# A change to a kernel

A Trainium2 kernel in raw Bass. Each change is traced through the code before it is run; then its result is given, and at the end why.

## The inputs

From the reference program:

~~~python
kernel_name = 'mk_adaln_d1_jaxref_r4_a2eb44'
~~~

The reference program's inputs, by name, type and shape:

~~~text
L0_attn_x: float32 [8, 1024, 256]
L0_attn_wq: float32 [256, 256]
L0_attn_aq: float32 [16, 256]
L0_attn_bq: float32 [256, 16]
L0_attn_wk: float32 [256, 256]
L0_attn_ak: float32 [16, 256]
L0_attn_bk: float32 [256, 16]
L0_attn_wv: float32 [256, 256]
L0_attn_av: float32 [16, 256]
L0_attn_bv: float32 [256, 16]
L0_attn_wo: float32 [256, 256]
L0_attn_ao: float32 [16, 256]
L0_attn_bo: float32 [256, 16]
L0_ffn_Wg: float32 [4, 256]
L0_ffn_bg: float32 [4]
L0_ffn_Wi: float32 [1024, 256]
L0_ffn_Wo: float32 [256, 1024]
L0_ffn_A: float32 [4, 4, 256]
L0_ffn_B: float32 [4, 1024, 4]
L0_c: float32 [8, 256]
L0_wmod: float32 [256, 1536]
~~~

## The kernel

This version passes the check below. Parts that the changes do not touch are left out, as marked.

~~~python
from contextlib import ExitStack
import concourse.bass as bass
from concourse import mybir
F32 = mybir.dt.float32
BF16 = mybir.dt.bfloat16
I32 = mybir.dt.int32
ALU = mybir.AluOpType
ACT = mybir.ActivationFunctionType
AX = mybir.AxisListType
P = 128
DH = 16
HG = 4
SPLIT = 6
Q_PARTS = (0, 0, 1, 1, 0, 2)
K_PARTS = (0, 1, 0, 1, 2, 0)
KS = SPLIT * DH
BIG = -3.0e38
LN_EPS = 1e-5
RSQRT_SEED = float(0x5F3759DF)
GATE_MIN = 0.25
DENSE = frozenset("su t1 pj vp ct op t2 rt rx mt rb fa wa ce nm".split())
GOES_ON = {"fa": "fb", "wa": "w"}
def attention_units():
    return [(c, kt) for c in range(2) for kt in range(4 * (c + 1))]
UNITS = attention_units()
NU = len(UNITS)
GROUPS = 4
MAX_BANKS = 3
SCORE_BANKS = 2
NM_UNIT = NU - 3
HALF_READ = (7, NU - 1)
VG_UNIT = 8
V_FREE = (GROUPS - 2) * NU + VG_UNIT + 1
V_NEEDED = (GROUPS - 1) * NU + VG_UNIT
def max_steps():
    steps = []
    for qt in range(8):
        if qt >= 4:
            steps += [(h, 1, qt, 0) for h in range(HG)]
        heads = {0: [4], 1: [2, 2] if qt < 4 else [2, 1, 1]}.get(qt % 4, [1] * HG)
        steps += [(sum(heads[:i]), n, qt, qt // 4) for i, n in enumerate(heads)]
    assert len(steps) % MAX_BANKS == 0
    return steps
def unit_queries(c, kt):
    q0 = max(kt * P, c * 512)
    return q0, (c + 1) * 512 - q0
def score_steps(slot, c, kt):
    n = unit_queries(c, kt)[1]
    heads = {128: 4, 256: 2}.get(n, 1)
    return [("qk", slot, c, kt, h, heads) for h in range(0, HG, heads)]
def max_keys(qt, chunk):
    return min((qt + 1) * P - chunk * 512, 512)
def pe_cost(step):
    if step[0] == "mx":
        _, _, _, heads, qt, chunk = step
        return (max_keys(qt, chunk) + P * (qt // 4 == chunk)) * heads / 2.4
    return {"ct": 300, "op": 1750, "t1": 300, "t2": 300, "rt": 1000, "rx": 200, "mt": 500, "rb": 300,
            "pj": 1750, "vp": 1750, "fa": 1950, "fb": 250, "wa": 1750, "w": 1750, "ce": 450, "nm": 850}.get(step[0], 0)
def body_plan(pre, post, lead):
    queue = []
    def put(unit, *steps):
        queue.extend((unit, (s,)) for s in steps)
    early = [("pj", w, ot, half) for ot in range(2) for half in range(2) for w in "qk"]
    early.insert(4, ("ps", 0))
    late = [("vp", i) for i in range(4)]
    if post:
        put(1, ("ce", GROUPS - 1, 1))
    if pre:
        put(0, ("ls1",))
    if post:
        put(1, *[("ct", i) for i in range(4)])
    if pre:
        put(1, ("ln1",))
    if post:
        put(2, *[("op", i) for i in range(4)])
    if pre:
        put(3, *[("t1", i) for i in range(4)], ("xin",))
        put(4, *early[:5])
    if post:
        put(9, ("ls2",), ("ln2",))
# ... lines 81 to 94 left out
    elif pre:
        put(V_FREE, *late)
    unit_cost = [8 * 512 / 2.4 if kt < 4 * c else 8 * (512 - 128 * (kt % 4)) / 2.4 for c, kt in UNITS]
    row_maxima = [3, 4, 4, 4, 4, 5, 5, 5, 5, 0, 0, 0]
    parts_left = pre
    fixed = 8 * pe_cost(("ce",)) + 4 * pe_cost(("nm",))
    total = GROUPS * (sum(unit_cost) + sum(pe_cost(("mx", 0, *s)) for s in max_steps())) + fixed
    total += sum(pe_cost(s) for _, q in queue for s in q)
    spent = 0.0
# ... lines 104 to 106 left out
    for u in range(GROUPS * NU):
# ... lines 108 to 113 left out
        if k in (5, 1) and u > 1:
            pinned.append(("ce", g, 0) if k == 5 else ("ce", g - 1, 1))
        fillers = []
        first = sum(row_maxima[:k])
        mx = [("mx", (g + 1) % 2, *s) for s in max_steps()[first:first + row_maxima[k]]] if more else []
# ... lines 119 to 154 left out
def relus_covered(steps):
    steps = list(steps)
    for i in range(len(steps) - 1):
        if steps[i][0] == steps[i + 1][0] == "fb":
            near = [j for j in range(i + 2, len(steps)) if steps[j][0] in ("mx", "qk")]
            if near:
                steps.insert(i + 1, steps.pop(near[0]))
    return steps
def hidden_quads(half):
    return [(("fa", half, ft), ("fa", half, ft + 1), ("fb", half, ft), ("fb", half, ft + 1))
            for ft in range(0, 8, 2)]
# ... lines 166 to 173 left out
    mx = [("mx", 0, *s) for s in max_steps()]
# ... lines 175 to 177 left out
    plan += [("ms",), ("ps", 1), ("nm", 0)] + score_steps(0, *UNITS[0])
    return plan
def epilogue_plan():
    plan = [("xl",), ("ce", GROUPS - 1, 1)] + [("ct", i) for i in range(4)] + [("op", i) for i in range(4)]
    plan += [("ls2",), ("ln2",)] + [("t2", i) for i in range(4)] + [("rt",), ("rx",), ("ro",)]
    plan += [("mt", v) for v in range(2)] + [("rb", half) for half in range(2)]
    for half in range(2):
        for quad in hidden_quads(half):
            plan += quad
        plan += [s for t in range(4) for s in (("wa", half, t), ("w", half, t))]
    return plan
N_PROJECTION_SETUP = 9
N_SETUP = 19
# ... lines 191 to 222 left out
def walk(eng, batches, run, late=None):
    counts = {}
    bank_next = [0]
    def phase(plan, it):
        steps, bank_next[0] = with_banks(plan, bank_next[0])
        held_back = []
        for s, bank in steps:
            def done(name, now=dict(counts)):
                return now.get(name, 0)
            if held_back and s[0] not in ("mx", "pv", "qk"):
                run(*held_back.pop())
            if s[0] == late:
                held_back.append((s, done, it, bank))
            else:
                run(s, done, it, bank)
                if held_back and s[0] == "mx":
                    run(*held_back.pop())
            for n in tallied(s, bank):
                counts[n] = counts.get(n, 0) + 1
    phase(prologue_plan(), -1)
    phase(body_plan(pre=True, post=False, lead=True), 0)
    for it in range(1, batches - 1):
        phase(body_plan(pre=True, post=True, lead=True), it)
    phase(body_plan(pre=False, post=True, lead=False), batches - 1)
    phase(epilogue_plan(), batches)
def after(eng, sem, value):
    if value > 0:
        eng.wait_ge(sem, value)
def adaln_block(nc, x, wq, aq, bq, wk, ak, bk, wv, av, bv, wo, ao, bo, Wg, bg, Wi, Wo, A, Bm, c, wmod, out):
    NB, S, D = x.shape
    R = aq.shape[0]
    F = Wi.shape[0]
    E, RK, _ = A.shape
    T = S // P
    KC = D // P
    FT = F // P
    HB = S // 2
    LORA_SCALE = 1.0 / R
    SCORE_SCALE = float(DH) ** -0.5
    assert (S, D, R, F, E * RK, NB) == (1024, 256, DH, 1024, DH, 8)
    x_t = x.rearrange("b (t p) d -> b p t d", p=P)
    out_t = out.rearrange("b (t p) d -> b t p d", p=P)
    with ExitStack() as ctx:
        def sb(name, shape, dt=F32):
            return ctx.enter_context(nc.sbuf_tensor(name, shape, dt))
        def sem(name):
            return ctx.enter_context(nc.semaphore(name))
        ident = sb("ident", [P, P])
        ident_b = sb("ident_b", [P, P], BF16)
        causal_b = sb("causal_b", [P, P], BF16)
        w_t = sb("w_t", [P, 4, KC, D])
        wi_t = sb("wi_t", [P, KC, F])
        wo_t = sb("wo_t", [P, FT, D])
        rout_t = sb("rout_t", [P, KC, 32])
        b_stack = sb("b_stack", [P, F], BF16)
        bg_b = sb("bg_b", [P, E])
        prio = sb("prio", [P, T, E])
        mod_t = sb("mod_t", [P, NB, 8])
        mod1 = sb("mod1", [P, 4])
        mod2 = sb("mod2", [P, 4])
        gates_b = sb("gates_b", [P, 2 * D])
        xin = sb("xin", [P, T, D])
        x1 = sb("x1", [P, T, D])
        h_t = sb("h_t", [P, KC, S])
        ctx_n = sb("ctx_n", [P, T, D])
        c_t = sb("c_t", [P, KC, S])
        v_st = sb("v_st", [P, T, D])
        v_g = sb("v_g", [P, 2, T, HG, 32])
        q_part = sb("q_part", [P, 2, 3, S], BF16)
        k_part = sb("k_part", [P, 2, 3, S], BF16)
        rest = sb("rest", [P, 2, HB])
        q_st = sb("q_st", [P, 2, HG, S], BF16)
        k_st = sb("k_st", [P, 2, HG, S], BF16)
        probs = sb("probs", [P, 2, HG, HB])
        o_sb = sb("o_sb", [P, 2, HB])
        hid = sb("hid", [P, FT, HB])
        second = sb("second", [P, 2, HB])
        ob = sb("ob", [P, 2, D])
        ratio_b = sb("ratio_b", [P, 2, HB])
        low_st = sb("low_st", [P, 2, S], BF16)
        low_w = sb("low_w", [P, 2, T, SPLIT, DH], BF16)
        rout_sb = sb("rout_sb", [P, D])
        m_row = sb("m_row", [8, S], BF16)
        negm = sb("negm", [P, T, HG])
        negm_left = sb("negm_left", [P, T - 4, HG])
        m_w = sb("m_w", [P, T, HG, 2], BF16)
        rsum = sb("rsum", [P, 4, HG])
        stats = sb("stats", [P, T, 6])
        fence = sb("fence", [P, 4])
# ... lines 312 to 343 left out
        st = ctx.enter_context(nc.psum_tensor("st", [P, SCORE_BANKS, HB], F32))
        ov = ctx.enter_context(nc.psum_tensor("ov", [P, HB], F32))
        mxs = ctx.enter_context(nc.psum_tensor("mxs", [P, MAX_BANKS, HB], F32))
        dense = ctx.enter_context(nc.psum_tensor("dense", [P, 2, HB], F32))
        def dense_bank(bank):
            db = dense[:, bank or 0, :]
            return db, db.bitcast(BF16)
        of_group = [s[2:5] for u in UNITS for s in score_steps(0, *u)]
        assert len(of_group) % SCORE_BANKS == 0
        def score_bank(ch, kt, h0):
            return of_group.index((ch, kt, h0)) % SCORE_BANKS
        def evacuated(eng, done):
            for i in range(2):
                after(eng, dense_free[i], done(f"bank{i}"))
        q_d, k_d = (nc.dram_tensor(f"{w}_parts_scratch", [2, P, 3, S], BF16, kind="Internal").ap() for w in "qk")
        gates_d = nc.dram_tensor("gates_scratch", [NB, 2 * D], F32, kind="Internal").ap()
# ... lines 360 to 363 left out
        expert_in = sem("expert_in")
        zeroed = sem("zeroed")
        consts_ready = sem("consts_ready")
        ones_ready = sem("ones_ready")
        gates_out = sem("gates_out")
        setup_chain = sem("setup_chain")
        cond_exp = sem("cond_exp")
        xin_in = sem("xin_in")
        x1_in = sem("x1_in")
        gates_in = sem("gates_in")
        norm1_ready = sem("norm1_ready")
        norm2_ready = sem("norm2_ready")
        norm_chain = sem("norm_chain")
        dense_full = sem("dense_full")
        dense_free = [sem(f"dense_free{i}") for i in range(2)]
        base_full = sem("base_full")
        relu_done = sem("relu_done")
        part1_ready = sem("part1_ready")
        rest_ready = sem("rest_ready")
        part2_ready = sem("part2_ready")
        part3_ready = sem("part3_ready")
        stack_in = [[sem(f"stack_in{s}{half}") for half in range(2)] for s in range(2)]
        parts_out = [sem(f"parts_out{i}") for i in range(2)]
        max_full = sem("max_full")
        max_free = sem("max_free")
        negm_split = sem("negm_split")
        negm_ready = sem("negm_ready")
        negm_hi = sem("negm_hi")
        m_row_in = sem("m_row_in")
        scores_ready = sem("scores_ready")
        exp_done = sem("exp_done")
        fenced = sem("fenced")
        masked = sem("masked")
        vg_ready = sem("vg_ready")
        pv_done = sem("pv_done")
        ov_free = sem("ov_free")
        rsum_ready = sem("rsum_ready")
        x1_ready = sem("x1_ready")
        route_chain = sem("route_chain")
        route_diff = sem("route_diff")
        route_exp = sem("route_exp")
        route_ready = sem("route_ready")
        hid_ready = sem("hid_ready")
        out_scaled = sem("out_scaled")
        out_ready = sem("out_ready")
        out_done = [sem(f"out_done{i}") for i in range(2)]
        WNAMES = "qkvo"
        NORM_LINKS = 2 * T + 1 + 2 + 3 * 3
        ROUTE_LINKS = 23
        block = ctx.enter_context(nc.Block())
        @block.sync
        def _(sp):
            sp.dma_start(c_raw[0:NB, :], c).then_inc(cond_in, 16)
            sp.dma_start(wmod_sb, wmod.rearrange("(k p) n -> p k n", p=P)).then_inc(wmod_in, 16)
            sp.dma_start(xin[:, :, :], x_t[0]).then_inc(xin_in, 16)
            sp.wait_ge(zeroed, 2)
            for m, (w, a, b) in enumerate(((wq, aq, bq), (wk, ak, bk), (wv, av, bv), (wo, ao, bo))):
                sp.dma_start(w_raw[:, m], w.rearrange("(t p) d -> p t d", p=P)).then_inc(projections_in, 16)
# ... lines 422 to 431 left out
            def run(step, done, it, bank):
                kind, *a = step
                db, db_b = dense_bank(bank)
                if kind == "xin":
                    after(sp, dense_full, done("full"))
                    sp.dma_start(xin[:, :, :], x_t[(it + 2) % NB]).then_inc(xin_in, 16)
                elif kind == "xl":
# ... lines 439 to 442 left out
                elif kind == "ps":
                    ot = a[0]
                    sp.wait_ge(part3_ready, done("pj"))
                    for s in range(2):
                        for half in range(2):
                            after(sp, stack_in[s][half], done(f"rs{s}{half}") * (2 * SPLIT * 16))
                    for dst, src in ((q_d, q_part), (k_d, k_part)):
                        sp.dma_start(dst[ot], src[:, ot, :, :]).then_inc(parts_out[ot], 16)
                elif kind == "rs":
                    slot, half, g = a
                    ot, lower = divmod(g, 2)
                    after(sp, scores_ready, done("qk"))
                    sp.wait_ge(parts_out[ot], done(f"ps{ot}") * (2 * 16))
                    rows = slice(lower * HG * DH, (lower + 1) * HG * DH)
                    cols = slice(half * HB, (half + 1) * HB)
                    for s in range(SPLIT):
                        for dst, src, part in ((q_st, q_d, Q_PARTS[s]), (k_st, k_d, K_PARTS[s])):
                            heads = src[ot, rows, part, cols].rearrange("(j d) n -> d j n", j=HG)
                            sp.dma_start(dst[s * DH:(s + 1) * DH, slot, :, cols],
                                         heads).then_inc(stack_in[slot][half], 16)
                elif kind == "nm":
                    sp.wait_ge(dense_free[bank], done(f"bank{bank}") + 1)
                    for j in range(HG):
                        sp.dma_start(q_st[KS:KS + 2, a[0], j, :], m_row[2 * j:2 * j + 2, :]).then_inc(m_row_in, 16)
                elif kind == "w":
                    half, t = a
                    sp.wait_ge(out_ready, done("w") + 2)
                    sp.dma_start(out_t[it - 1, 4 * half + t], ob[:, t % 2, :]).then_inc(out_done[t % 2], 16)
            walk(sp, NB, run)
            for s in out_done:
                sp.wait_ge(s, 16 * (NB * T // 2 + 1))
        @block.gpsimd
        def _(pool):
            nc.gpsimd.memset(fence[:, 0:3], 0.0).then_inc(consts_ready, 1)
            nc.gpsimd.memset(a_pad, 0.0).then_inc(zeroed, 1)
            nc.gpsimd.memset(r_raw[0:32, :], 0.0).then_inc(zeroed, 1)
            nc.gpsimd.memset(bt_pad, 0.0).then_inc(zeroed, 1)
            nc.gpsimd.memset(ident[:, :], 0.0).then_inc(zeroed, 1)
            nc.gpsimd.memset(causal_b[:, :], 0.0).then_inc(zeroed, 1)
            pool.wait_ge(zeroed, 5)
            nc.gpsimd.affine_select(out=ident[:, :], in_=ident[:, :], compare_op=ALU.not_equal, fill=1.0,
                                    base=0, pattern=[[-1, P]], channel_multiplier=1).then_inc(zeroed, 1)
            pool.wait_ge(zeroed, 6)
            nc.gpsimd.tensor_copy(ident_b[:, :], ident[:, :]).then_inc(consts_ready, 1)
            nc.gpsimd.affine_select(out=causal_b[:, :], in_=causal_b[:, :], compare_op=ALU.is_ge, fill=BIG,
                                    base=0, pattern=[[-1, P]], channel_multiplier=1).then_inc(consts_ready, 1)
            nc.gpsimd.memset(v_g[:, :, :, :, :], 0.0).then_inc(zeroed, 1)
            pool.wait_ge(zeroed, 7)
            nc.gpsimd.memset(v_g[:, :, :, :, DH:DH + 1], 1.0).then_inc(consts_ready, 1)
            for e in range(E):
                nc.gpsimd.memset(prio[:, :, e:e + 1], float(E - e)).then_inc(consts_ready, 1)
            pool.wait_ge(consts_ready, 8)
            nc.gpsimd.memset(k_st[KS:KS + 2, :, :, :], 1.0).then_inc(ones_ready, 1)
            pool.wait_ge(ones_ready, 1)
            for i in range(2):
                nc.gpsimd.memset(ob[:, i, :], 0.0).then_inc(out_done[i], 16)
            nc.gpsimd.memset(fence[:, 0:1], 0.0).then_inc(out_ready, 1)
            def run(step, done, it, bank):
                kind, *a = step
                if kind == "qk":
                    slot, ch, kt, h0, heads = a
                    if kt // 4 == ch and h0 + heads == HG:
                        par = UNITS.index((ch, kt)) % 2
                        pool.wait_ge(exp_done, done("qk") + 1)
                        after(pool, fenced, done("qk diagonal"))
                        nc.gpsimd.tensor_tensor(fence[:, 0:1], fence[:, 1:2], fence[:, 2:3],
                                                ALU.mult).then_inc(fenced, 1)
                        tri = probs[:, par, :, 0:P]
                        nc.gpsimd.affine_select(
                            out=tri, in_=tri, compare_op=ALU.is_ge, fill=0.0, base=0,
                            pattern=[[0, HG], [1, P]], channel_multiplier=-1).then_inc(masked, 1)
                elif kind == "pj":
                    which, ot, half = a
                    dst = (q_part if which == "q" else k_part)[:, ot, :, half * HB:(half + 1) * HB]
                    par = 0 if which == "q" else 1
                    pool.wait_ge(part2_ready, done("pj") + 1)
                    nc.gpsimd.tensor_tensor(dst[:, 2, :], rest[:, par, :], dst[:, 1, :],
                                            ALU.subtract).then_inc(part3_ready, 1)
                elif kind == "fb":
                    half, ft = a
                    pool.wait_ge(dense_free[bank], done(f"bank{bank}"))
                    nc.gpsimd.tensor_tensor(hid[:, ft, :], hid[:, ft, :], second[:, ft % 2, :],
                                            ALU.add).then_inc(hid_ready, 1)
                elif kind == "w":
                    half, t = a
                    pool.wait_ge(dense_free[bank], done(f"bank{bank}"))
                    nc.gpsimd.tensor_tensor(ob[:, t % 2, :], ob[:, t % 2, :], x1[:, 4 * half + t, :],
                                            ALU.add).then_inc(out_ready, 1)
            walk(pool, NB, run)
        @block.tensor
        def _(pe):
            def setup(i, db, db_b):
                if i == 0:
                    pe.wait_ge(consts_ready, 8)
                    pe.wait_ge(setup_chain, 3)
                    for k in range(KC):
                        last = nc.tensor.transpose(db[:, k * NB:(k + 1) * NB], c_sil[0:NB, k * P:(k + 1) * P],
                                                   ident[0:NB, 0:NB])
                elif i == 1:
                    pe.wait_ge(wmod_in, 16)
                    for n, piece in enumerate((0, 1, 2, 3, 6, 7, 8, 9)):
                        for k in range(KC):
                            last = nc.tensor.matmul(db[:, n * NB:(n + 1) * NB],
                                                    wmod_sb[:, k, piece * P:(piece + 1) * P], cond_t[:, k, :],
                                                    start=(k == 0), stop=(k == KC - 1))
# ... lines 548 to 553 left out
                elif i <= 4:
                    pe.wait_ge(projections_in, 12 * 16)
                    for n in range(2):
                        for t in range(KC):
                            last = nc.tensor.matmul(db[0:R, n * D + t * P:n * D + (t + 1) * P],
                                                    b_raw[:, 2 * (i - 3) + n, t, :], ident[:, :],
                                                    start=True, stop=True)
                elif i <= 8:
                    m = i - 5
                    for k in range(KC):
                        for t in range(KC):
                            o = db[:, k * D + t * P:k * D + (t + 1) * P]
                            nc.tensor.matmul(o, w_raw[:, m, t, k * P:(k + 1) * P], ident[:, :],
                                             start=True, stop=False)
                            last = nc.tensor.matmul(o, a_pad[:, m, k * P:(k + 1) * P],
                                                    bt_pad[:, m, t * P:(t + 1) * P], start=False, stop=True)
                elif i <= 12:
                    pe.wait_ge(ffn_in, 4 * 16)
                    pe.wait_ge(ones_ready, 1)
                    k, half = divmod(i - 9, 2)
                    for t in range(4):
                        last = nc.tensor.transpose(db[:, t * P:(t + 1) * P],
                                                   wi_raw[:, 4 * half + t, k * P:(k + 1) * P], ident[:, :])
                elif i <= 16:
                    for n in range(2):
                        for t in range(KC):
                            ft = 2 * (i - 13) + n
                            last = nc.tensor.transpose(db[:, n * D + t * P:n * D + (t + 1) * P],
                                                       wo_raw[:, t, ft * P:(ft + 1) * P], ident[:, :])
                elif i == 17:
                    pe.wait_ge(expert_in, 16 * (1 + E))
                    for k in range(KC):
                        last = nc.tensor.transpose(db[:, k * 32:(k + 1) * 32], r_raw[0:32, k * P:(k + 1) * P],
                                                   ident[0:32, 0:32])
                elif i == 18:
                    pe.wait_ge(setup_chain, 17)
                    for t in range(FT):
                        last = nc.tensor.transpose(db_b[0:KS, t * P:(t + 1) * P],
                                                   eb_w[:, t].rearrange("p s n -> p (s n)"), ident_b[:, :])
                return last
            def turned(db, f):
                for t in range(4):
                    last = nc.tensor.transpose(db[:, t * P:(t + 1) * P], f(t), ident[:, :])
                return last
            def run(step, done, it, bank):
                kind, *a = step
                db, db_b = dense_bank(bank)
                if kind == "mx":
                    slot, h0, heads, qt, chunk = a
                    n = max_keys(qt, chunk)
                    k0 = chunk * HB
                    bank_m = max_steps().index(tuple(a[1:])) % MAX_BANKS
                    after(pe, max_free, done("mx") - MAX_BANKS + 1)
                    for part in range(1 + qt // 4):
                        pe.wait_ge(stack_in[slot][part], done(f"rs{slot}{part}") * (2 * SPLIT * 16))
                    for j in range(heads):
                        last = nc.tensor.matmul(mxs[:, bank_m, j * n:(j + 1) * n],
                                                q_st[0:KS, slot, h0 + j, qt * P:(qt + 1) * P],
                                                k_st[0:KS, slot, h0 + j, k0:k0 + n], start=True, stop=True)
                        if qt // 4 == chunk:
                            last = nc.tensor.matmul(mxs[:, bank_m, (j + 1) * n - P:(j + 1) * n], ident_b[:, :],
                                                    causal_b[:, :], start=False, stop=True, skip_group_check=True)
                    last.then_inc(max_full, 1)
                elif kind == "qk":
                    slot, ch, kt, h0, heads = a
                    q0, n = unit_queries(ch, kt)
                    if (ch, kt, h0) == (*UNITS[0], 0):
                        pe.wait_ge(m_row_in, done("nm") * (HG * 16))
                    after(pe, exp_done, done("qk") - SCORE_BANKS + 1)
                    for j in range(heads):
                        last = nc.tensor.matmul(st[:, score_bank(ch, kt, h0), j * n:(j + 1) * n],
                                                k_st[0:KS + 2, slot, h0 + j, kt * P:(kt + 1) * P],
                                                q_st[0:KS + 2, slot, h0 + j, q0:q0 + n], start=True, stop=True)
                    last.then_inc(scores_ready, 1)
                elif kind == "pv":
                    slot, ch, kt = a
                    q0, n = unit_queries(ch, kt)
                    par = UNITS.index((ch, kt)) % 2
                    if kt == 0:
                        after(pe, ov_free, done("ov"))
                        pe.wait_ge(vg_ready, done("vg"))
                    pe.wait_ge(exp_done, done("scored") + len(score_steps(slot, ch, kt)))
                    if kt // 4 == ch:
                        pe.wait_ge(masked, done("pv diagonal") + 1)
                    for j in range(HG):
                        last = nc.tensor.matmul(ov[32 * j:32 * j + 32, HB - n:HB], v_g[:, slot, kt, j, :],
                                                probs[:, par, j, 0:n],
                                                start=(kt == 0), stop=(kt == 4 * ch + 3))
                    last.then_inc(pv_done, 1)
                elif kind == "fb":
                    half, ft = a
                    pe.wait_ge(relu_done, done("fb") + 1)
                    nc.tensor.matmul(db[:, :], b_stack[0:KS, ft * P:(ft + 1) * P],
                                     low_st[0:KS, 1, half * HB:(half + 1) * HB], start=False, stop=True,
                                     skip_group_check=True).then_inc(dense_full, 1)
                elif kind == "w":
                    half, t = a
                    for ft in range(FT // 2, FT):
                        if t == 0 and ft in (FT // 2, FT - 2):
                            pe.wait_ge(hid_ready, done("fb") - (2 if ft < FT - 2 else 0))
                        last = nc.tensor.matmul(db[:, 0:D], hid[:, ft, t * P:(t + 1) * P], wo_t[:, ft, :],
                                                start=False, stop=(ft == FT - 1))
                    last.then_inc(dense_full, 1)
                elif kind in DENSE:
                    if step[0:2] in (("su", 1), ("su", 5), ("ct", 0), ("op", 0)) or kind in ("rt", "rx") or step in (
                            ("pj", "q", 0, 0), ("fa", 0, 0)):
                        evacuated(pe, done)
                    else:
                        after(pe, dense_free[bank], done(f"bank{bank}"))
                    if kind == "su":
# ... lines 664 to 686 left out
                    elif kind == "nm":
                        pe.wait_ge(negm_split, done("ms"))
                        for t in range(T):
                            last = nc.tensor.transpose(db_b[0:2 * HG, t * P:(t + 1) * P],
# ... lines 691 to 734 left out
        def _(act):
            def setup(i, db, db_b, done):
                if i == 0:
                    act.wait_ge(cond_in, 16)
                    nc.scalar.activation(c_sig[0:NB, :], c_raw[0:NB, :], ACT.Exp, scale=-1.0).then_inc(cond_exp, 1)
                act.wait_ge(dense_full, done("full") + 1)
                if i == 0:
                    return nc.scalar.copy(cond_t, db[:, 0:KC * NB].rearrange("p (k b) -> p k b", k=KC))
# ... lines 743 to 762 left out
            def run(step, done, it, bank):
                kind, *a = step
                db, db_b = dense_bank(bank)
                if kind == "qk":
# ... lines 767 to 772 left out
                    nc.scalar.activation(probs[:, par, h0:h0 + heads, 0:n],
                                         st[:, score_bank(ch, kt, h0), 0:heads * n].rearrange("p (j q) -> p j q", q=n),
                                         ACT.Exp, scale=SCORE_SCALE).then_inc(exp_done, 1)
                    return
                if kind == "ov":
# ... lines 778 to 792 left out
                if kind == "fa":
# ... lines 794 to 796 left out
                    return
                act.wait_ge(dense_full, done("full") + 1)
                if kind in ("t1", "t2"):
                    k, half = divmod(a[0], 2)
                    dst, mod = (h_t, mod1) if kind == "t1" else (c_t, mod2)
                    nc.scalar.activation(dst[:, k, half * HB:(half + 1) * HB], db[:, :], ACT.Identity,
                                         scale=mod[:, 2 + k:3 + k], bias=mod[:, k:k + 1]).then_inc(dense_free[bank], 1)
                elif kind == "pj":
                    which, ot, half = a
# ... lines 806 to 808 left out
                    after(act, parts_out[ot], done(f"ps{ot}") * (2 * 16))
                    nc.scalar.copy(dst[:, 0, :], db[:, :]).then_inc(part1_ready, 1)
                elif kind == "vp":
                    after(act, vg_ready, done("vg"))
                    nc.scalar.copy(v_st[:, 2 * a[0]:2 * a[0] + 2, :],
                                   db[:, :].rearrange("p (t d) -> p t d", t=2)).then_inc(dense_free[bank], 1)
                elif kind == "ct":
                    k, half = divmod(a[0], 2)
                    nc.scalar.copy(c_t[:, k, half * HB:(half + 1) * HB], db[:, :]).then_inc(dense_free[bank], 1)
                elif kind == "rt":
                    nc.scalar.copy(rout_sb[:, :], db[:, 0:D]).then_inc(dense_free[bank], 1)
# ... lines 820 to 823 left out
                elif kind == "nm":
                    nc.scalar.copy(m_row[:, :], db_b[0:2 * HG, :]).then_inc(dense_free[bank], 1)
            walk(act, NB, run)
        @block.vector
        def _(dve):
            links = {"setup": 0}
            def setup_link(ins):
                links["setup"] += 1
                ins.then_inc(setup_chain, 1)
                dve.wait_ge(setup_chain, links["setup"])
            def setup_before():
                dve.wait_ge(cond_exp, 1)
                setup_link(nc.vector.tensor_scalar_add(c_sig[0:NB, :], c_sig[0:NB, :], 1.0))
                setup_link(nc.vector.reciprocal(c_sig[0:NB, :], c_sig[0:NB, :]))
                setup_link(nc.vector.tensor_tensor(c_sil[0:NB, :], c_sig[0:NB, :], c_raw[0:NB, :], ALU.mult))
                setup_link(nc.vector.memset(negm[:, :, :], 0.0))
            def setup_expert():
                dve.wait_ge(expert_in, 16 * (1 + E))
                setup_link(nc.vector.tensor_copy(eb_w[:, :, 0, :], eb_raw))
                setup_link(nc.vector.tensor_tensor(eb_rest, eb_raw, eb_w[:, :, 0, :], ALU.subtract))
                setup_link(nc.vector.tensor_copy(eb_w[:, :, 1, :], eb_rest))
                setup_link(nc.vector.tensor_tensor(eb_w[:, :, 4, :], eb_rest, eb_w[:, :, 1, :], ALU.subtract))
                setup_link(nc.vector.tensor_copy(eb_w[:, :, 2, :], eb_w[:, :, 0, :]))
                setup_link(nc.vector.tensor_copy(eb_w[:, :, 3, :], eb_w[:, :, 1, :]))
                setup_link(nc.vector.tensor_copy(eb_w[:, :, 5, :], eb_w[:, :, 0, :]))
            def setup_gates():
# ... lines 850 to 859 left out
                setup_link(nc.vector.scalar_tensor_tensor(
                    out=gate_raw[0:NB, :], in0=gate_sgn[0:NB, :], scalar=-1.0, in1=gate_abs[0:NB, :],
                    op0=ALU.add, op1=ALU.mult))
            def norm_stats(src, n):
                links = n * NORM_LINKS
                for t in range(T):
                    nc.vector.bn_stats(stats[:, t, :], src[:, t, :]).then_inc(norm_chain, 1)
                dve.wait_ge(norm_chain, links + T)
                nc.vector.memset(fence[:, 3:4], 0.0)
                for t in range(T):
                    nc.vector.bn_aggr(mv[:, t, :], stats[:, t, :]).then_inc(norm_chain, 1)
            def normalise(src, dst, n, ready):
                k = [2 * T]
                def link(ins):
                    k[0] += 1
                    ins.then_inc(norm_chain, 1)
                    dve.wait_ge(norm_chain, n * NORM_LINKS + k[0])
# ... lines 877 to 892 left out
            def route(n, it):
                k = [0]
                def link(ins):
                    k[0] += 1
                    ins.then_inc(route_chain, 1)
                    dve.wait_ge(route_chain, n * ROUTE_LINKS + k[0])
                d, ex, v, sel1, d2, v2, sel2, wt = (rv[:, i] for i in range(8))
                top, s1, m2, s2, total, w1, r = (rs_[:, i] for i in range(7))
                def wide(s):
                    return s.unsqueeze(2).broadcast_to([P, T, E])
# ... lines 903 to 918 left out
                dve.wait_ge(route_exp, n + 1)
                link(nc.vector.tensor_reduce(total, ex, axis=AX.X, op=ALU.add))
                link(nc.vector.reciprocal(w1, total))
                link(nc.vector.tensor_tensor(wt, ex, sel2, ALU.mult))
                link(nc.vector.tensor_reduce(r, wt, axis=AX.X, op=ALU.add))
                link(nc.vector.tensor_copy(ratio_w[:, :, :], r.unsqueeze(2).broadcast_to([P, T, P])))
                link(nc.vector.tensor_tensor(d2, sel2, sel1, ALU.subtract))
# ... lines 926 to 933 left out
                link(last)
                full = lowf[:, :, :, :].rearrange("p v t n -> p (v t) n")
                left = lowr[:, :, :, :].rearrange("p v t n -> p (v t) n")
                stack = low_w[:, :, :, :, :].rearrange("p v t s n -> p (v t) s n")
                nvt = 2 * T
                link(nc.vector.tensor_copy(stack[:, :, 0:2, :], full.unsqueeze(2).broadcast_to([P, nvt, 2, DH])))
                nc.vector.tensor_copy(stack[:, :, 4, :], full).then_inc(route_chain, 1)
                k[0] += 1
                link(nc.vector.tensor_tensor(left, full, stack[:, :, 0, :], ALU.subtract))
                link(nc.vector.tensor_copy(stack[:, :, 2:4, :], left.unsqueeze(2).broadcast_to([P, nvt, 2, DH])))
                assert k[0] == ROUTE_LINKS, k[0]
                nc.vector.tensor_tensor(stack[:, :, 5, :], left, stack[:, :, 2, :],
                                        ALU.subtract).then_inc(route_ready, 1)
            def run(step, done, it, bank):
# ... lines 948 to 954 left out
                        dve.wait_ge(consts_ready, 8)
                    elif a[0] == N_PROJECTION_SETUP:
                        setup_expert()
                elif kind == "ls1":
                    dve.wait_ge(xin_in, 16 * (done("ls1") + 1))
                    norm_stats(xin, done("ls1") + done("ls2"))
                elif kind == "ln1":
                    nc.vector.tensor_copy(mod1[:, :], mod_t[:, it + 1, 0:4] if isinstance(it, int)
                                          else mod_t[:, bass.ds(it + 1, 1), 0:4].rearrange("p b n -> p (b n)"))
                    normalise(xin, xin, done("ln1") + done("ln2"), norm1_ready)
                elif kind == "ls2":
                    dve.wait_ge(x1_ready, done("op"))
                    norm_stats(x1, done("ls1") + done("ls2"))
                elif kind == "ln2":
                    nc.vector.tensor_copy(mod2[:, :], mod_t[:, it - 1, 4:8] if isinstance(it, int)
                                          else mod_t[:, bass.ds(it - 1, 1), 4:8].rearrange("p b n -> p (b n)"))
                    normalise(x1, x2n, done("ln1") + done("ln2"), norm2_ready)
                elif kind == "ro":
                    evacuated(dve, done)
                    route(done("ro"), it)
                elif kind == "mx":
                    slot, h0, heads, qt, chunk = a
                    n = max_keys(qt, chunk)
                    dve.wait_ge(max_full, done("mx") + 1)
                    src = mxs[:, max_steps().index(tuple(a[1:])) % MAX_BANKS, 0:heads * n].rearrange("p (j k) -> p j k", k=n)
                    dst = negm[:, qt] if chunk == qt // 4 else negm_left[:, qt - 4]
                    nc.vector.tensor_reduce(dst[:, h0:h0 + heads], src, axis=AX.X, op=ALU.max,
                                            negate=True).then_inc(max_free, 1)
                elif kind == "vg":
                    g = a[0]
                    if g == 0:
                        evacuated(dve, done)
                    after(dve, pv_done, done("pv") - VG_UNIT - 1)
                    nc.vector.tensor_copy(
                        v_g[:, g % 2, :, :, 0:DH],
                        v_st[:, :, HG * DH * g:HG * DH * (g + 1)].rearrange("p t (j d) -> p t j d", j=HG)
                    ).then_inc(vg_ready, 1)
                elif kind == "ms":
                    dve.wait_ge(max_free, done("mx"))
                    nc.vector.tensor_tensor(negm[:, 4:T, :], negm[:, 4:T, :], negm_left[:, :, :],
                                            ALU.min).then_inc(negm_ready, 1)
                    dve.wait_ge(negm_ready, done("ms") + 1)
                    nc.vector.tensor_copy(m_w[:, :, :, 0], negm[:, :, :]).then_inc(negm_hi, 1)
                    dve.wait_ge(negm_hi, done("ms") + 1)
                    nc.vector.tensor_tensor(m_w[:, :, :, 1], negm[:, :, :], m_w[:, :, :, 0],
                                            ALU.subtract).then_inc(negm_split, 1)
                elif kind == "pj":
                    which, ot, half = a
                    dst = (q_part if which == "q" else k_part)[:, ot, :, half * HB:(half + 1) * HB]
                    par = 0 if which == "q" else 1
                    dve.wait_ge(part1_ready, done("pj") + 1)
                    after(dve, part3_ready, done("pj") - 1)
                    nc.vector.tensor_tensor(rest[:, par, :], db[:, :], dst[:, 0, :],
                                            ALU.subtract).then_inc(dense_free[bank], 1)
                    dve.wait_ge(dense_free[bank], done(f"bank{bank}") + 1)
                    nc.vector.tensor_copy(dst[:, 1, :], rest[:, par, :]).then_inc(part2_ready, 1)
                elif kind == "ce":
                    g, ch = a
                    dve.wait_ge(dense_full, done("full") + 1)
                    o = db[:, :].rearrange("p (q j e) -> p q j e", q=4, j=HG)
                    nc.vector.reciprocal(rsum[:, :, :], o[:, :, :, DH]).then_inc(rsum_ready, 1)
                    dve.wait_ge(rsum_ready, done("ce") + 1)
                    nc.vector.tensor_tensor(
                        ctx_n[:, 4 * ch:4 * ch + 4, HG * DH * g:HG * DH * (g + 1)].rearrange(
                            "p q (j d) -> p q j d", j=HG),
                        o[:, :, :, 0:DH], rsum[:, :, :].unsqueeze(3).broadcast_to([P, 4, HG, DH]),
                        ALU.mult).then_inc(dense_free[bank], 1)
                elif kind == "op":
                    i = a[0]
                    if i == 0:
                        dve.wait_ge(gates_in, 16 * done("xl"))
                        dve.wait_ge(x1_in, 16 * done("xl"))
                    dve.wait_ge(dense_full, done("full") + 1)
                    if i >= 2:
                        dve.wait_ge(x1_ready, done("op") - 1)
# ... lines 1030 to 1034 left out
                    nc.vector.tensor_tensor(x1[:, 2 * i:2 * i + 2, :], x1[:, 2 * i:2 * i + 2, :], scaled,
                                            ALU.add).then_inc(x1_ready, 1)
                elif kind == "rx":
                    dve.wait_ge(dense_full, done("full") + 1)
                    for s in range(2):
                        last = nc.vector.tensor_copy(
# ... lines 1041 to 1043 left out
                elif kind == "fb":
                    half, ft = a
                    dve.wait_ge(dense_full, done("full") + 1)
                    if (half, ft) >= (0, 2):
                        dve.wait_ge(hid_ready, done("fb") - 1)
                    nc.vector.scalar_tensor_tensor(out=second[:, ft % 2, :], in0=db[:, :], scalar=0.0,
                                                   in1=ratio_b[:, half, :], op0=ALU.max,
                                                   op1=ALU.mult).then_inc(dense_free[bank], 1)
                elif kind == "w":
                    half, t = a
                    dve.wait_ge(dense_full, done("full") + 1)
                    dve.wait_ge(out_done[t % 2], 16 * (done(f"w{t % 2}") + 1))
                    nc.vector.scalar_tensor_tensor(out=ob[:, t % 2, :], in0=db[:, 0:D],
# ... lines 1057 to 1060 left out
_INS = ["L0_attn_x", "L0_attn_wq", "L0_attn_aq", "L0_attn_bq", "L0_attn_wk", "L0_attn_ak", "L0_attn_bk",
        "L0_attn_wv", "L0_attn_av", "L0_attn_bv", "L0_attn_wo", "L0_attn_ao", "L0_attn_bo", "L0_ffn_Wg",
        "L0_ffn_bg", "L0_ffn_Wi", "L0_ffn_Wo", "L0_ffn_A", "L0_ffn_B", "L0_c", "L0_wmod"]
def kernel(**inputs):
# ... lines 1065 to 1069 left out
    for name in _INS:
        a = np.ascontiguousarray(inputs[name])
        arrays[f"in_{name}"] = a
        args.append(nc.dram_tensor(f"in_{name}", a.shape, mybir.dt.from_np(a.dtype), kind="ExternalInput").ap())
    x = inputs["L0_attn_x"]
    args.append(nc.dram_tensor("out_x", x.shape, F32, kind="ExternalOutput").ap())
# ... lines 1076 to 1079 left out
~~~

## The check

Each version is built for the chip and then run in the instruction-level simulator with its race detector on. The run must end, and the outputs must be finite and agree with the reference within bounds. A version can fail by a data race, a semaphore race, a deadlock, NaN or inf, wrong values, a read of memory that it has not written, or a refusal by the build. The simulator fills memory that was never written with NaN and refuses most reads of bytes that still belong to an earlier tile.

## Change 1, to the kernel above

~~~diff
--- before.py
+++ after.py
@@ -15,6 +15,7 @@
 K_PARTS = (0, 1, 0, 1, 2, 0)
 KS = SPLIT * DH
 BIG = -3.0e38
+FAR = 3.0e38
 LN_EPS = 1e-5
 RSQRT_SEED = float(0x5F3759DF)
 GATE_MIN = 0.25
@@ -53,7 +54,7 @@
 def pe_cost(step):
     if step[0] == "mx":
         _, _, _, heads, qt, chunk = step
-        return (max_keys(qt, chunk) + P * (qt // 4 == chunk)) * heads / 2.4
+        return max_keys(qt, chunk) * heads / 2.4
     return {"ct": 300, "op": 1750, "t1": 300, "t2": 300, "rt": 1000, "rx": 200, "mt": 500, "rb": 300,
             "pj": 1750, "vp": 1750, "fa": 1950, "fb": 250, "wa": 1750, "w": 1750, "ce": 450, "nm": 850}.get(step[0], 0)
 def body_plan(pre, post, lead):
@@ -269,7 +270,7 @@
             return ctx.enter_context(nc.semaphore(name))
         ident = sb("ident", [P, P])
         ident_b = sb("ident_b", [P, P], BF16)
-        causal_b = sb("causal_b", [P, P], BF16)
+        mask_b = sb("mask_b", [P, HB], BF16)
         w_t = sb("w_t", [P, 4, KC, D])
         wi_t = sb("wi_t", [P, KC, F])
         wo_t = sb("wo_t", [P, FT, D])
@@ -387,7 +388,6 @@
         max_full = sem("max_full")
         max_free = sem("max_free")
         negm_split = sem("negm_split")
-        negm_ready = sem("negm_ready")
         negm_hi = sem("negm_hi")
         m_row_in = sem("m_row_in")
         scores_ready = sem("scores_ready")
@@ -478,13 +478,13 @@
             nc.gpsimd.memset(r_raw[0:32, :], 0.0).then_inc(zeroed, 1)
             nc.gpsimd.memset(bt_pad, 0.0).then_inc(zeroed, 1)
             nc.gpsimd.memset(ident[:, :], 0.0).then_inc(zeroed, 1)
-            nc.gpsimd.memset(causal_b[:, :], 0.0).then_inc(zeroed, 1)
+            nc.gpsimd.memset(mask_b[:, :], 0.0).then_inc(zeroed, 1)
             pool.wait_ge(zeroed, 5)
             nc.gpsimd.affine_select(out=ident[:, :], in_=ident[:, :], compare_op=ALU.not_equal, fill=1.0,
                                     base=0, pattern=[[-1, P]], channel_multiplier=1).then_inc(zeroed, 1)
             pool.wait_ge(zeroed, 6)
             nc.gpsimd.tensor_copy(ident_b[:, :], ident[:, :]).then_inc(consts_ready, 1)
-            nc.gpsimd.affine_select(out=causal_b[:, :], in_=causal_b[:, :], compare_op=ALU.is_ge, fill=BIG,
+            nc.gpsimd.affine_select(out=mask_b[:, HB - P:HB], in_=mask_b[:, HB - P:HB], compare_op=ALU.is_ge, fill=BIG,
                                     base=0, pattern=[[-1, P]], channel_multiplier=1).then_inc(consts_ready, 1)
             nc.gpsimd.memset(v_g[:, :, :, :, :], 0.0).then_inc(zeroed, 1)
             pool.wait_ge(zeroed, 7)
@@ -610,9 +610,6 @@
                         last = nc.tensor.matmul(mxs[:, bank_m, j * n:(j + 1) * n],
                                                 q_st[0:KS, slot, h0 + j, qt * P:(qt + 1) * P],
                                                 k_st[0:KS, slot, h0 + j, k0:k0 + n], start=True, stop=True)
-                        if qt // 4 == chunk:
-                            last = nc.tensor.matmul(mxs[:, bank_m, (j + 1) * n - P:(j + 1) * n], ident_b[:, :],
-                                                    causal_b[:, :], start=False, stop=True, skip_group_check=True)
                     last.then_inc(max_full, 1)
                 elif kind == "qk":
                     slot, ch, kt, h0, heads = a
@@ -976,10 +973,21 @@
                     slot, h0, heads, qt, chunk = a
                     n = max_keys(qt, chunk)
                     dve.wait_ge(max_full, done("mx") + 1)
-                    src = mxs[:, max_steps().index(tuple(a[1:])) % MAX_BANKS, 0:heads * n].rearrange("p (j k) -> p j k", k=n)
-                    dst = negm[:, qt] if chunk == qt // 4 else negm_left[:, qt - 4]
-                    nc.vector.tensor_reduce(dst[:, h0:h0 + heads], src, axis=AX.X, op=ALU.max,
-                                            negate=True).then_inc(max_free, 1)
+                    full = mxs[:, max_steps().index(tuple(a[1:])) % MAX_BANKS, 0:heads * n]
+                    if chunk < qt // 4:
+                        nc.vector.tensor_reduce(negm_left[:, qt - 4, h0:h0 + heads],
+                                                full.rearrange("p (j k) -> p j k", k=n), axis=AX.X, op=ALU.max,
+                                                negate=True).then_inc(max_free, 1)
+                    else:
+                        if chunk:
+                            dve.wait_ge(max_free, done("mx") - (HG - 1))
+                        for j in range(heads):
+                            least = negm_left[:, qt - 4, h0 + j:h0 + j + 1] if chunk else FAR
+                            last = nc.vector.tensor_tensor_reduce(
+                                out=full[:, j * n:(j + 1) * n], in0=full[:, j * n:(j + 1) * n],
+                                in1=mask_b[:, HB - n:HB], scale=-1.0, scalar=least, op0=ALU.add, op1=ALU.min,
+                                accum_out=negm[:, qt, h0 + j:h0 + j + 1])
+                        last.then_inc(max_free, 1)
                 elif kind == "vg":
                     g = a[0]
                     if g == 0:
@@ -991,9 +999,6 @@
                     ).then_inc(vg_ready, 1)
                 elif kind == "ms":
                     dve.wait_ge(max_free, done("mx"))
-                    nc.vector.tensor_tensor(negm[:, 4:T, :], negm[:, 4:T, :], negm_left[:, :, :],
-                                            ALU.min).then_inc(negm_ready, 1)
-                    dve.wait_ge(negm_ready, done("ms") + 1)
                     nc.vector.tensor_copy(m_w[:, :, :, 0], negm[:, :, :]).then_inc(negm_hi, 1)
                     dve.wait_ge(negm_hi, done("ms") + 1)
                     nc.vector.tensor_tensor(m_w[:, :, :, 1], negm[:, :, :], m_w[:, :, :, 0],
~~~

### Trace

1. The hunks in order.
   - `FAR = 3.0e38` is added.
   - `pe_cost` for "mx" drops the mask term.
   - `causal_b` [P,128] becomes `mask_b` [P,512] bf16.
   - Semaphore `negm_ready` is removed.
   - The Pool memset covers `mask_b`, and the `affine_select` works on its last 128 columns.
   - The PE "mx" step loses the identity-times-mask matmul into `mxs`.
   - The DVE "mx" step splits. Left chunks are reduced into `negm_left`. Diagonal chunks get one `tensor_tensor_reduce` per head, in place in `mxs`, with `negm` as `accum_out` and `negm_left` or `FAR` as the starting scalar, behind a wait on `max_free` where `chunk` is 1.
   - "ms" loses the `ALU.min` merge and its `negm_ready` wait.

2. Space and plan. `mask_b` grows from 256 to 1024 bytes per partition, 768 more. The SBUF total cannot be formed, since lines 312 to 343 are left out; the growth is small. `pe_cost` only steers filler placement in `body_plan`, partly left out. Every engine walks the same plan, so the semaphore counts stay consistent across engines.

3. Who writes `mask_b` before its first read? Pool zeroes it, incrementing `zeroed`. It then waits `zeroed` 5 and 6 before the `affine_select`. The increments before the 5-wait are `a_pad`, `r_raw`, `bt_pad`, `ident` and `mask_b`, which is five. The select increments `consts_ready`. That semaphore totals fence 1, `ident_b` 1, mask 1, ones 1 and `prio` 4, which is 8 with E = 4. PE's first setup step waits `consts_ready` 8, and every `mx` matmul follows it on PE. DVE then waits `max_full`, so the mask is complete. Closed.

4. Is the mask value right? For n = 512 the slice is `mask_b[:, 0:512]`, with the triangle on the last 128 keys. For n = 128 it is `mask_b[:, 384:512]`, the triangle alone. These are the columns the removed matmul touched, `(j + 1) * n - P:(j + 1) * n`. With scale -1, each element becomes -(score + mask) and `ALU.min` takes the smallest, which is the negated maximum. A masked key gives about 3.0e38, finite in fp32 and never the minimum. The values are finite and right if the scalar seeds the reduction.

5. Are the operands legal? `in0` is PSUM fp32, `in1` is SBUF bf16, and the output is PSUM fp32. The PSUM page of the Trainium skill allows one PSUM tensor input per VectorE instruction and 4-byte writes. There is one PSUM input and the write is fp32. The seed is a [P,1] SBUF operand. The Trainium skill does not say whether this builder call takes one; nothing printed refuses it.

6. Is a bank reused too early? PE at step k waits `max_free` >= k-2, so step k-3, the last user of its bank, has incremented. In a four-head step only the last `tensor_tensor_reduce` increments. The vector queue is strict FIFO, and the increment is on the last instruction of the step. PE and DVE are therefore separated per bank, and the in-place writes land before reuse, given that vector instructions finish in order.

7. The step list, to test the new wait.
   - qt 0 gives one step, qt 1 two, qt 2 four and qt 3 four: indices 0 to 10.
   - qt 4 gives left steps 11, 12, 13, 14 for heads 0 to 3, then step 15 = (0, 4, 4, 1), because `qt % 4 == 0` selects `[4]`.
   - qt 5 gives left steps 16 to 19, then heads `[2, 1, 1]` at 20, 21, 22.
   - qt 6 has left steps 23 to 26, then 27 to 30. qt 7 has 31 to 34, then 35 to 38. The total is 39, a multiple of 3.

8. Late trip, qt 7, head 3, step 38. `done("mx")` is 38 in the first group, so the wait is `max_free` >= 35. Head 3's left reduce is step 34, whose increment is the 35th. The wait is exact. Step 35 waits 32, and head 0 is step 31, the 32nd increment. For single-head diagonal steps after four left steps, `HG - 1` is the right distance.

9. Middle trip, qt 5. Step 20 has two heads and waits 17, which covers head 0 (step 16) only. Head 1 is step 17 and needs 18. DVE also waits `max_full` >= 21, and PE issued that matmul after `after(pe, max_free, done("mx") - MAX_BANKS + 1)`, which is 18. Head 1 is covered through PE. Step 21 reads head 2 (step 18, needing 19), and PE supplies 19. Step 22 reads head 3 (step 19, needing 20), and PE supplies 20. All closed by the PE wait.

10. First trip, qt 4, step 15 with four heads. The wait is `max_free` >= 15 - 3 = 12, covering step 11, head 0. PE's wait supplies 15 - 2 = 13, covering step 12, head 1. The loop `for j in range(heads)` then reads `negm_left[:, 0, 2:3]` at j = 2 and `negm_left[:, 0, 3:4]` at j = 3. These are written by steps 13 and 14, whose increments are the 14th and 15th. Neither printed wait requires them.

11. Does being on the same queue order these? The VectorE page of the Trainium skill states that the drain does not make a same-engine read-after-write safe, and reports exactly a [P,1] statistic from a reduce, used as the next instruction's scalar, being read stale. It adds that one intervening vector instruction removed the effect in measurement. Here j = 0 to 2 intervene before head 3 is read, so stale values are less likely. That is a measured timing effect, not a semaphore order. The kernel's own style agrees: `rsum` and `negm_hi` are each followed by a wait before the dependent read.

12. Could another wait in the walk supply the order? `row_maxima` `[3, 4, 4, 4, 4, ...]` puts steps 11 to 14 in unit 3 and step 15 in unit 4. A filler with a DVE self-wait, such as "pj", could fall between them. Its placement lies in left-out lines of `body_plan`. "ce" is pinned at k = 1 and 5, not between them. The prologue lays down all `max_steps()` for slot 0; lines 175 to 177 are left out, so interleaving there is unknown. No printed line makes `max_free` reach 15 before step 15's reads.

13. The removed `negm_ready` wait. "ms" still waits `max_free` >= `done("mx")`, so all 39 steps are complete before `negm` is copied into `m_w`. The next group's `negm_left` writes follow that wait, so the write-after-read pair across groups closes.

14. Weighing. Masking, bank reuse, constants and "ms" hold. The one open place is the four-head step at qt 4, where a fixed distance of `HG - 1` covers head 0, PE's wait covers head 1, and heads 2 and 3 of `negm_left` are read with no semaphore ordering them after their writers. It recurs in every group. A refusal of the new instruction is possible but unsupported by any line. The forecast is a data race on `negm_left`.

Verdict before the run: it fails with a data race (chance of passing: 22 in 100).

### Result

The version failed with a data race.

~~~text
RaceCondition: Single-core race (core 0)
READ(negm_left) without proper synchronization with prior op WRITE(negm_left) which is DVE instruction #107, but this READ is only synchronized with DVE instructions through #106.
Prior Instruction I-20727 : DVE TensorReduce wait:S[max_full]>=14 out=[dt.float32@negm_left_set+2:[[16, 128], [1, 1]]] in=[dt.float32@mxs_set+512:[[1536, 128], [512, 1], [1, 512]]] op=AluOpType.max axis=AxisListType.X negate=True  update:S[max_free]++1
Current Instruction I-20734 : DVE TENSOR_TENSOR_REDUCE_ADD_MIN out=[dt.float32@mxs_set+256:[[1536, 128], [1, 128]], dt.float32@negm_set+18:[[32, 128], [1, 1]]] in=[dt.float32@mxs_set+256:[[1536, 128], [1, 128]], dt.bfloat16@mask_b_set+384:[[512, 128], [1, 128]], dt.float32@negm_left_set+2:[[16, 128], [1, 1]], -1] isa_opcode=174 verify=True op_name=TENSOR_TENSOR_REDUCE_ADD_MIN rd1_en=True subdim=0 shape=CustomDveShape.TTSS imm2=0.0 row=1 perf_max=0 stateful=False 
~~~

## Trying a fix

Step 10 found it: the message's `negm_left` column 2 is head 2, written by step 13 (DVE #107, `max_full` >= 14); order reaches only #106, step 12. `done("mx") - (HG - 1)` must become `done("mx")`, covering head 3 and qt 5 too.

~~~diff
--- before.py
+++ after.py
@@ -981,5 +981,5 @@
                     else:
                         if chunk:
-                            dve.wait_ge(max_free, done("mx") - (HG - 1))
+                            dve.wait_ge(max_free, done("mx"))
                         for j in range(heads):
                             least = negm_left[:, qt - 4, h0 + j:h0 + j + 1] if chunk else FAR
~~~

At step 15 of the first group the wait becomes 15, so all four left reduces, steps 11 to 14, have finished before any seed is read. Every awaited increment belongs to an earlier vector instruction in the same queue, so no deadlock arises, and no count or space changes. What remains open is whether the new instruction's seed and scale give the right maxima, which the race may have hidden. A pass is likely. Chance of passing: 85 in 100.

The patched version passed the check.

The pass confirms the missing order and, within the check's bounds, the new instruction's values; it was not run on a chip. The wait cures the fault but over-orders. "must become" is too strong: step 15 needs 15, yet step 20 needs 18 of 20 and step 38 needs 35 of 38. Given up is the freedom of a diagonal step after qt 4 to start before the step ahead of it has finished.

## Why change 1 failed

The rule is the checker's: a read needs order after its writer, by a wait of its own engine or through another engine's, or by an explicit drain, even where one engine does both.

Before the change no "mx" step read `negm_left`. Its only reader was the merge in "ms", which came after `dve.wait_ge(max_free, done("mx"))` and so after all 39 steps. The change moved that read up into the diagonal steps and left the full wait behind.

On a chip, the VectorE page says the drain does not protect a same-engine read of a [P,1] statistic, but that one intervening Vector instruction removed the stale read in its measurements. Here step 14 and the instructions of heads 0 and 1 intervene, so harm is unlikely, though no run on a chip shows it.

The trace in hindsight. The forecast was right, and step 10 decided it. The last sentence of step 8 is too wide: steps 21 and 22 are single-head diagonal steps, yet their waits of 18 and 19 fall one short of the 19 and 20 they need, and, as step 9 finds, PE closes them. The recount agrees: 39 steps, qt 4 at indices 11 to 15, 768 added bytes, and PE supplying 18, 19 and 20 for steps 20 to 22.

The result settles step 5: the instruction built with an SBUF [P,1] seed. It also settles step 12 for the prologue, since the writer's wait, `max_full` >= 14, belongs to the first group: nothing there supplied the missing order. The failing run did not reach the body, so what step 12 leaves open about fillers there was not tested without the wait. The sentence "It recurs in every group" in step 14 therefore claims more than is shown: the message reports the first group, and the later ones rest on left-out lines of `body_plan`. The patched version ran to the end with outputs within the bounds, which agrees with the values of step 4 and shows no second fault. Step 11's caution about a chip stays unsettled by the simulator.

To carry over. When a wait uses a fixed distance back in a list of steps of varying size, recompute it for each kind of step and check the writer of every value that the step reads, counting the order that other engines' waits supply.
